# A change to a kernel

A Trainium2 kernel in raw Bass. Each change is traced through the code before it is run; then its result is given, and at the end why.

## The inputs

From the reference program:

~~~python
kernel_name = 'mk_sandwich_d1_jaxref_r4_43bb7a'
~~~

The reference program's inputs, by name, type and shape:

~~~text
L0_attn_x: float32 [2, 4096, 256]
L0_attn_Wq: float32 [256, 256]
L0_attn_bq: float32 [256]
L0_attn_Wk: float32 [256, 256]
L0_attn_bk: float32 [256]
L0_attn_Wv: float32 [256, 256]
L0_attn_bv: float32 [256]
L0_attn_Wo: float32 [256, 256]
L0_attn_bo: float32 [256]
L0_ffn_k0: bool [512, 1024]
L0_ffn_k1: bool [1024, 1024]
L0_ffn_k2: bool [1024, 256]
L0_ffn_s0: float32 []
L0_ffn_s1: float32 []
L0_ffn_s2: float32 []
~~~

## The kernel

This version passes the check below. Parts that the changes do not touch are left out, as marked.

~~~python
from contextlib import ExitStack
import numpy as np
import concourse.bass as bass
from concourse import mybir
F32 = mybir.dt.float32
F32R = mybir.dt.float32r
F16 = mybir.dt.float16
U8 = mybir.dt.uint8
U32 = mybir.dt.uint32
ALU = mybir.AluOpType
ACT = mybir.ActivationFunctionType
P = 128
B, L, E = 2, 4096, 256
HEADS = 16
HD = E // HEADS
F = 1024
T = 4
CH = T * P
NB = L // CH
NCH = B * NB
KE = E // P
KF = F // P
G = 4
GW = E // G
VW = P + 1
# ... lines 26 to 28 left out
OUT_SCALE = 8.0 / H1_SCALE
def shape_tables():
# ... lines 31 to 37 stand in the diff
    mask = (r // HD == c // HD).astype(np.float32)
    return rows, cols, ident, mask
def build(nc, x, wq_t, wkv_t, wo_t, bq, bkv, bo, k0, k1, k2, scales, rows_d, cols_d, ident_d, mask_d, out):
    ctx = ExitStack()
    with ctx:
        def sb(name, shape, dt=F32):
            return ctx.enter_context(nc.sbuf_tensor(name, shape, dt))
        def sem(name):
            return ctx.enter_context(nc.semaphore(name))
# ... lines 47 to 53 left out
        wkv_hi = sb("wkv_hi", [P, KE, 2 * E], F32R)
        wkv_lo = sb("wkv_lo", [P, KE, 2 * E], F32R)
# ... lines 56 to 58 left out
        bkv_row = sb("bkv_row", [P, 2 * E])
# ... lines 60 to 67 left out
        ocs = sb("ocs", [P, 3])
        xa = sb("xa", [P, T, E])
        xn = sb("xn", [P, T, E])
        xt_hi = sb("xt_hi", [P, KE, CH], F32R)
        xt_lo = sb("xt_lo", [P, KE, CH], F32R)
        q_all = sb("q_all", [P, KE, L])
        kv = sb("kv", [P, 2, 2 * E])
# ... lines 75 to 89 left out
        x1n = sb("x1n", [P, T, E])
        ob = sb("ob", [P, T, E])
# ... lines 92 to 106 left out
        k2_u8 = h1_lo[:].bitcast(U8).rearrange("p k c -> p (k c)")[:, 4 * F:4 * F + KF * E].rearrange(
            "p (k f) -> p k f", k=KF)
        w0_half = h2_hi[:].rearrange("p k c -> p (k c)").rearrange("p (k f) -> p k f", k=4)
        class Norm:
# ... lines 111 to 117 stand in the diff
                self.nmr = sb(name + "_nmr", [P, T])
# ... lines 119 to 125 stand in the diff
                self.s_nmr = sem(name + "_nmr_done")
        ln_a, ln_o, ln_2, ln_f = Norm("ln_a"), Norm("ln_o"), Norm("ln_2"), Norm("ln_f")
        def bank(name):
            return ctx.enter_context(nc.psum_tensor(name, [P, 512], F32))
        acc = [bank("acc0"), bank("acc1")]
# ... lines 131 to 136 stand in the diff
        s_xr = sem("xr_loaded")
        s_rows = sem("pos_rows_loaded")
        s_free = sem("fo_free")
# ... lines 140 to 147 left out
        s_xn = sem("xn_ready")
        s_xtp = sem("xt_in_psum")
        s_xth = sem("xt_hi_ready")
        s_xtl = sem("xt_lo_ready")
        s_qp = sem("q_in_psum")
        s_q = sem("q_kept")
        s_kvp = sem("kv_in_psum")
        s_kv = sem("kv_biased")
        s_hi = sem("kv_hi_ready")
        s_lo = sem("kv_lo_ready")
        s_pc = sem("pos_in_v")
        s_acc = sem("acc_step_done")
        s_accz = sem("acc_closed")
        s_sum = sem("kv_sum_ready")
# ... lines 162 to 164 left out
        s_kvl = sem("kvt_lo_ready")
        s_qs = sem("q_sin_ready")
        s_qc = sem("q_cos_ready")
        s_qh = sem("qsc_hi_ready")
        s_ql = sem("qsc_lo_ready")
        s_atp = sem("att_in_psum")
# ... lines 171 to 175 left out
        s_op = sem("o_in_psum")
        s_ob = sem("o_biased")
        s_on = sem("o_normed")
        s_x1n = sem("x1n_ready")
        s_x1 = sem("x1_kept")
        s_xn2 = sem("xn2_ready")
        s_x2p = sem("x2_in_psum")
        s_x2h = sem("x2_hi_ready")
        s_x2l = sem("x2_lo_ready")
# ... lines 185 to 187 left out
        s_yp = sem("y_in_psum")
        s_fc = sem("f_scale_ready")
        s_fo = sem("f_normed")
# ... lines 191 to 196 stand in the diff
        block = ctx.enter_context(nc.Block())
        @block.sync
        def _(sp):
            def load_x(a):
# ... lines 201 to 219 stand in the diff
            sp.dma_start(wkv_f, wkv_t.rearrange("(k p) f -> p k f", p=P)).then_inc(s_first, 16)
            sp.dma_start(wq_f, wq_t.rearrange("(k p) f -> p k f", p=P)).then_inc(s_first, 16)
            sp.dma_start(wo_f, wo_t.rearrange("(k p) f -> p k f", p=P)).then_inc(s_first, 16)
            sp.dma_start(bq_col[:], bq.rearrange("(k p) -> p k", p=P), allow_slow_non_contiguous=True).then_inc(s_first, 16)
# ... lines 224 to 230 left out
            sp.dma_start(k0_u8.bitcast(U32), k0.rearrange("(k p) f -> p k f", p=P)).then_inc(s_late, 16)
            half = KF // 2
            sp.dma_start(k1_u8[:, 0:half].bitcast(U32), k1[0:half * P].rearrange("(k p) f -> p k f", p=P)).then_inc(s_late, 16)
# ... lines 234 to 255 stand in the diff
        def _(pe):
            def mm(dst, lhs, rhs, start, stop):
                return nc.tensor.matmul(dst, lhs, rhs, start=start, stop=stop)
            def passes(dst, pairs, acc_open=False):
                last = None
                n = 0
                for (lh, ll), (rh, rl) in pairs:
                    for u, v in ((lh, rh), (lh, rl), (ll, rh)):
                        last = mm(dst, u, v, n == 0 and not acc_open, n == 3 * len(pairs) - 1 and not acc_open)
                        n += 1
                return last
            def transpose_x(a):
                pe.wait_ge(s_xn, a * T + T)
                for h in range(KE):
                    for t in range(T):
                        last = nc.tensor.transpose(wp[h][:, t * P:(t + 1) * P], xn[:, t, h * P:(h + 1) * P], ident[:])
                    last.then_inc(s_xtp, 1)
            def project_q(a):
                pe.wait_ge(s_xtl, a * KE + KE)
                for h in range(KE):
# ... lines 276 to 288 stand in the diff
                pe.wait_ge(s_pc, (a * T + t + 1) * 2)
                b = t % 2
                for h in range(KE):
                    m = slice(h * P, (h + 1) * P)
                    last = passes(acc[h][:, 0:2 * VW], [((k_hi[:, b, m], k_lo[:, b, m]),
# ... lines 294 to 299 left out
            def close_acc():
                for h in range(KE):
                    last = mm(acc[h][:, 0:2 * VW], zero_l[:], wkv_hi[:, 0, 0:2 * VW], False, True)
                last.then_inc(s_accz, 1)
            def attend(c, g):
                pe.wait_ge(s_ql, c * G + g + 1)
                if g >= 2:
                    pe.wait_ge(s_att, c * G + g - 1)
                passes(wp[g % 2][:], [((kvt_hi[:, g, :], kvt_lo[:, g, :]), (qsc_hi[:, g, :], qsc_lo[:, g, :]))]
                       ).then_inc(s_atp, 1)
# ... lines 310 to 318 left out
            def transpose_x2(c):
                pe.wait_ge(s_xn2, c * T + T)
                for h in range(KE):
                    for t in range(T):
                        last = nc.tensor.transpose(wp[h][:, t * P:(t + 1) * P], ob[:, t, h * P:(h + 1) * P], ident[:])
                    last.then_inc(s_x2p, 1)
# ... lines 325 to 333 left out
            def layer0(f):
                pe.wait_ge(s_x2l, f * KE + KE)
                for j in range(KF):
                    hidden(f, j, w0, x2_hi, x2_lo, KE)
            def layer1(f, j):
                if j == 0:
                    pe.wait_ge(s_hl, f * 2 * KF + KF)
                hidden(f, KF + j, w1, h1_hi, h1_lo, KF)
            def layer2(f, t):
# ... lines 343 to 345 left out
                dst = yp[t // 2][:, (t % 2) * E:(t % 2 + 1) * E]
                for k in range(KF):
                    mm(dst, h2_hi[:, k, m], w2[:, k, :], k == 0, False)
                    last = mm(dst, h2_lo[:, k, m], w2[:, k, :], False, k == KF - 1)
# ... lines 350 to 352 left out
            pe.wait_ge(s_wlo, 3)
            pe.wait_ge(s_zero, 1)
# ... lines 355 to 464 stand in the diff
                layer2(f, t)
        @block.scalar
        def _(act):
            def std(ln, n, scale=1.0 / E):
# ... lines 469 to 474 stand in the diff
                    nc.scalar.activation(xt_hi[:, h, :], wp[h][:], ACT.Copy).then_inc(s_xth, 1)
            def keep_q(a, pos):
                for h in range(KE):
                    act.wait_ge(s_qp, a * KE + h + 1)
                    nc.scalar.activation(q_all[:, h, bass.ds(pos * CH, CH)], wp[h][:], ACT.Relu,
                                         bias=bq_col[:, h:h + 1]).then_inc(s_q, 1)
            def split_kv(a, t, pos):
# ... lines 482 to 487 left out
                for s in range(2):
                    at = pos_cols[:, bass.ds(pos, 1), t, s:s + 1].rearrange("p o s -> p (o s)")
                    nc.scalar.activation(v_hi[:, b, :, s, 0:P], v, ACT.Copy, scale=at).then_inc(s_hi, 1)
            def split_q(c):
                for g in range(G):
# ... lines 493 to 503 stand in the diff
                    act.wait_ge(s_x2p, c * KE + h + 1)
                    nc.scalar.activation(x2_hi[:, h, :], wp[h][:], ACT.Copy).then_inc(s_x2h, 1)
            def hidden(f, n):
                act.wait_ge(s_hp, f * 2 * KF + n + 1)
                dst = (h1_hi if n < KF else h2_hi)[:, n % KF, :]
                nc.scalar.activation(dst, ffp[n % 2][:], ACT.Relu).then_inc(s_hh, 1)
            def layer0(f):
                for n in range(KF):
# ... lines 512 to 519 stand in the diff
                act.wait_ge(s_free, f * 16 + 16)
                for t in range(T):
                    nc.scalar.activation(fo[:, t, :], yp[t // 2][:, (t % 2) * E:(t % 2 + 1) * E], ACT.Identity,
                                         bias=ln_f.nmr[:, t:t + 1], scale=ln_f.std[:, t:t + 1]).then_inc(s_fo, 1)
            act.sem_inc(s_free, 16)
            act.wait_ge(s_zero, 2)
# ... lines 526 to 623 stand in the diff
        @block.vector
        def _(dve):
# ... lines 626 to 673 stand in the diff
                low(k_lo[:, b, :], kv[:, b, 0:E], k_hi[:, b, :].bitcast(F32), ALU.max).then_inc(s_lo, 1)
                v = kv[:, b, E:2 * E].rearrange("p (h c) -> p h c", h=KE)
                for s in range(2):
                    at = pos_cols[:, bass.ds(pos, 1), t, s:s + 1].rearrange("p o s -> p (o s)")
                    low(v_lo[:, b, :, s, 0:P], v, v_hi[:, b, :, s, 0:P].bitcast(F32), ALU.mult, at
                        ).then_inc(s_lo, 1)
            def head_matrices(b):
# ... lines 681 to 685 left out
                for g in range(G):
                    r0, h = (g % 2) * GW, g // 2
                    src = slice(r0, r0 + GW)
                    num = slice(r0, r0 + GW)
                    dn = slice(GW - r0, 2 * GW - r0)
                    for s in range(2):
                        o0 = r0 if s == 0 else GW - r0
                        dst = slice(o0, o0 + GW)
                        nc.vector.tensor_tensor(kvt[dst, g, num], kv_sum[src, h, s, r0:r0 + GW], mask[src, :],
                                                ALU.mult).then_inc(s_kvt, 1)
# ... lines 696 to 708 stand in the diff
                                            q_all[r0:r0 + GW, g // 2, bass.ds(pos * CH, CH)],
                                            pos_rows[r0:r0 + GW, 1, :], ALU.mult).then_inc(s_qc, 1)
            def split_q(c):
                for g in range(G):
                    dve.wait_ge(s_qh, c * G + g + 1)
                    nc.vector.tensor_tensor(qsc_lo[:, g, :], qsc[:, g, :], qsc_hi[:, g, :].bitcast(F32),
                                            ALU.subtract).then_inc(s_ql, 1)
            def divide(c, k):
# ... lines 717 to 724 left out
                for g in (2 * k, 2 * k + 1):
                    r0 = (g % 2) * GW
                    nc.vector.tensor_tensor(att[r0:r0 + GW, k, :], wp[g % 2][r0:r0 + GW, :], att[r0:r0 + GW, k, :],
                                            ALU.mult).then_inc(s_att, 1)
            def split_att(c, k):
                dve.wait_ge(s_ath, c * KE + k + 1)
# ... lines 731 to 752 stand in the diff
                    nc.vector.tensor_tensor(x2_lo[:, h, :], wp[h][:], x2_hi[:, h, :], ALU.subtract
                                            ).then_inc(s_x2l, 1)
            def hidden(f, n):
                dve.wait_ge(s_hh, f * 2 * KF + n + 1)
                hi, lo = (h1_hi, h1_lo) if n < KF else (h2_hi, h2_lo)
                low(lo[:, n % KF, :], ffp[n % 2][:], hi[:, n % KF, :], ALU.max).then_inc(s_hl, 1)
# ... lines 759 to 777 stand in the diff
            nc.vector.tensor_tensor(pos_lo[:], pos_cols[:], pos_hi[:].bitcast(F32), ALU.subtract).then_inc(s_poslo, 1)
            for n, (lo, full, hi) in enumerate(((wkv_lo, wkv_f, wkv_hi), (wq_lo, wq_f, wq_hi))):
# ... lines 780 to 797 left out
            dve.wait_ge(s_sc, 7)
            nc.vector.scalar_tensor_tensor(out=ocs[:, 2:3], in0=ocs[:, 1:2], scalar=1.0 / E, in1=ocs[:, 1:2],
# ... lines 800 to 962 stand in the diff
            pool.wait_ge(s_w0h, 1)
            nc.gpsimd.tensor_tensor(w0[:], w0_half[:, 0:KE], w0_half[:, KE:2 * KE], ALU.subtract).then_inc(s_ffw, 1)
            nc.gpsimd.tensor_scalar(w1[:], k1_u8, ksc[:, 0:1], ksc[:, 1:2], ALU.mult, ALU.add).then_inc(s_ffw, 1)
            nc.gpsimd.tensor_scalar(w2[:], k2_u8, 2.0, -1.0, ALU.mult, ALU.add).then_inc(s_ffw, 1)
# ... lines 967 to 988 stand in the diff
    import concourse.bacc as bacc
# ... lines 990 to 992 left out
    def rows(*v):
# ... lines 994 to 1019 left out
~~~

## The check

Each version is built for the chip and then run in the instruction-level simulator with its race detector on. The run must end, and the outputs must be finite and agree with the reference within bounds. A version can fail by a data race, a semaphore race, a deadlock, NaN or inf, wrong values, a read of memory that it has not written, or a refusal by the build. The simulator fills memory that was never written with NaN and refuses most reads of bytes that still belong to an earlier tile. The race detector takes semaphore waits and drains, with what follows from them, as order. Queue order serves between TensorE's matmuls and transposes, except in the row-tile case below; on another engine it does not order a compute instruction's write after an earlier compute instruction's read, whatever the distance. It also counts as data races, when nothing orders them, two engines on one PSUM bank and 32-partition quadrant, reads included; two matmuls from different row tiles of one tiling mode into one bank and quadrant; and two Pool instructions in which different Q7 cores both read or both write the same 16 partitions, the cores being counted from each operand's start partition. A wait on an engine's compute instruction covers its earlier compute instructions. Most reads of SBUF or PSUM bytes last written under another tensor's name are refused, padding included.

## Change 1, to the kernel above

~~~diff
--- before.py
+++ after.py
@@ -31,7 +31,7 @@
     idx = (np.float32(np.pi / 2) * np.arange(1, L + 1, dtype=np.float32) / np.float32(L)).astype(np.float32)
     sc = np.stack([np.sin(idx), np.cos(idx)]).astype(np.float32)
     by = sc.reshape(2, NB, P, T)
-    rows = np.ascontiguousarray(by.transpose(1, 0, 3, 2)).reshape(NB, 2 * CH)
+    rows = np.tile(by.transpose(1, 0, 3, 2).reshape(NB, 2 * CH), (B, 1))
     cols = np.ascontiguousarray(by.transpose(2, 1, 3, 0)).reshape(P, NB * T * 2)
     ident = np.eye(P, dtype=np.float32)
     r, c = np.arange(P)[:, None] % GW, np.arange(GW)[None, :]
@@ -111,7 +111,6 @@
             def __init__(self, name):
                 self.stats = sb(name + "_stats", [P, T, 6])
                 self.d = sb(name + "_d", [P, 4, T])
-                self.mean = sb(name + "_mean", [P, T])
                 self.var = sb(name + "_var", [P, T])
                 self.std = sb(name + "_std", [P, T])
                 self.rstd = sb(name + "_rstd", [P, T])
@@ -119,7 +118,6 @@
                 self.s_stats = sem(name + "_stats_done")
                 self.s_d = sem(name + "_d_done")
                 self.s_d2 = sem(name + "_d2_done")
-                self.s_mean = sem(name + "_mean_done")
                 self.s_var = sem(name + "_var_done")
                 self.s_std = sem(name + "_std_done")
                 self.s_rstd = sem(name + "_rstd_done")
@@ -131,6 +129,7 @@
         ffp = [bank("ffp0"), bank("ffp1")]
         yp = [bank("yp0"), bank("yp1")]
         wp = [bank("wp0"), bank("wp1")]
+        wide = [ffp[0], ffp[1], yp[0], yp[1]]
         s_first = sem("first_loads")
         s_late = sem("late_loads")
         s_xa = sem("xa_loaded")
@@ -191,6 +190,9 @@
         s_out = sem("out_ready")
         x_c = x.rearrange("(c p t) e -> c p (t e)", p=P, t=T)
         out_c = out.rearrange("(c p t) e -> c p (t e)", p=P, t=T)
+        def after(eng, s, count):
+            if not isinstance(count, int) or count > 0:
+                eng.wait_ge(s, count)
         def pick(ap, i):
             return ap[bass.ds(i, 1)].rearrange("o p f -> (o p) f")
         FIRST_LOADS, LATE_LOADS = 8, 9
@@ -201,19 +203,18 @@
                 src = pick(x_c, a)
                 sp.wait_ge(s_xn, a * T)
                 sp.dma_start(xa[:].rearrange("p t e -> p (t e)"), src).then_inc(s_xa, 16)
-            def load_rows(c, pos):
-                src = rows_d[bass.ds(pos, 1), :].to_broadcast([P, 2 * CH])
-                sp.wait_ge(s_qs, c * G)
-                sp.wait_ge(s_qc, c * G)
+            def load_rows(c):
+                src = rows_d[bass.ds(c, 1), :].to_broadcast([P, 2 * CH])
+                after(sp, s_qs, c * G)
+                after(sp, s_qc, c * G)
                 sp.dma_start(pos_rows[:].rearrange("p s c -> p (s c)"), src).then_inc(s_rows, 16)
             def load_xr(c):
                 src = pick(x_c, c)
-                sp.wait_ge(s_x1, c)
-                sp.wait_ge(s_xn2, c * T)
+                after(sp, s_x1, c)
                 sp.dma_start(x1n[:].rearrange("p t e -> p (t e)"), src).then_inc(s_xr, 16)
             def store(f):
                 dst = pick(out_c, f)
-                sp.wait_ge(s_out, f + 1)
+                sp.wait_ge(s_out, f + 2)
                 sp.dma_start(dst, fo[:].rearrange("p t e -> p (t e)")).then_inc(s_free, 16)
             sp.dma_start(xa[:].rearrange("p t e -> p (t e)"), x_c[0]).then_inc(s_xa, 16)
             sp.dma_start(ident[:], ident_d).then_inc(s_first, 16)
@@ -234,22 +235,23 @@
             sp.dma_start(k1_u8[:, half:KF].bitcast(U32), k1[half * P:F].rearrange("(k p) f -> p k f", p=P)).then_inc(s_late, 16)
             sp.dma_start(k2_u8[:, 0:half].bitcast(U32), k2[0:half * P].rearrange("(k p) f -> p k f", p=P)).then_inc(s_late, 16)
             sp.dma_start(k2_u8[:, half:KF].bitcast(U32), k2[half * P:F].rearrange("(k p) f -> p k f", p=P)).then_inc(s_late, 16)
-            load_rows(0, 0)
+            load_rows(0)
             load_xr(0)
             with sp.Fori(1, NB + 1) as a:
                 load_x(a)
-            with sp.Fori(0, NB - 1) as f:
-                load_rows(f + 1, f + 1)
+            load_rows(1)
+            load_x(NB + 1)
+            with sp.Fori(0, NB - 2) as f:
+                load_x(f + (NB + 2))
                 load_xr(f + 1)
-                load_x(f + (NB + 1))
+                load_rows(f + 2)
                 store(f)
-            load_rows(NB, 0)
-            load_xr(NB)
-            store(NB - 1)
-            with sp.Fori(NB, NCH - 1) as f:
-                load_rows(f + 1, f - (NB - 1))
+            with sp.Fori(NB - 2, NCH - 2) as f:
                 load_xr(f + 1)
+                load_rows(f + 2)
                 store(f)
+            load_xr(NCH - 1)
+            store(NCH - 2)
             store(NCH - 1)
             sp.wait_ge(s_free, 16 * (NCH + 1))
         @block.tensor
@@ -276,13 +278,11 @@
                     m = slice(h * P, (h + 1) * P)
                     passes(wp[h][:], [((wq_hi[:, k, m], wq_lo[:, k, m]), (xt_hi[:, k, :], xt_lo[:, k, :]))
                                       for k in range(KE)]).then_inc(s_qp, 1)
-            def project_kv(a, t):
-                if t < 2:
-                    pe.wait_ge(s_q, a * KE + t + 1)
-                else:
-                    pe.wait_ge(s_kv, a * T + t - 1)
+            def project_kv(a, t, banks):
+                if t >= len(banks):
+                    pe.wait_ge(s_kv, a * T + t - len(banks) + 1)
                 m = slice(t * P, (t + 1) * P)
-                passes(wp[t % 2][:], [((xt_hi[:, k, m], xt_lo[:, k, m]), (wkv_hi[:, k, :], wkv_lo[:, k, :]))
+                passes(banks[t % len(banks)][:], [((xt_hi[:, k, m], xt_lo[:, k, m]), (wkv_hi[:, k, :], wkv_lo[:, k, :]))
                                       for k in range(KE)]).then_inc(s_kvp, 1)
             def sum_kv(a, t):
                 pe.wait_ge(s_lo, (a * T + t + 1) * 3)
@@ -355,110 +355,97 @@
             open_acc()
             with pe.Fori(0, NB) as a:
                 project_q(a)
-                project_kv(a, 0)
-                project_kv(a, 1)
-                sum_kv(a, 0)
-                project_kv(a, 2)
-                sum_kv(a, 1)
-                project_kv(a, 3)
-                pe.wait_ge(s_kv, a * T + T)
+                for t in range(T):
+                    project_kv(a, t, wide)
+                pe.wait_ge(s_q, a * KE + KE)
                 transpose_x(a + 1)
-                sum_kv(a, 2)
-                sum_kv(a, 3)
+                for t in range(T):
+                    sum_kv(a, t)
             close_acc()
-            pe.wait_ge(s_sum, KE)
+            project_q(NB)
+            for t in range(T):
+                project_kv(NB, t, wide)
+            pe.wait_ge(s_q, NB * KE + KE)
+            pe.wait_ge(s_kvl, 1)
+            attend(0, 0)
+            attend(0, 1)
             open_acc()
-            pe.wait_ge(s_xtl, NB * KE + KE)
-            pe.wait_ge(s_kvl, 1)
-            for g in range(G):
-                attend(0, g)
+            attend(0, 2)
+            attend(0, 3)
+            sum_kv(NB, 0)
+            sum_kv(NB, 1)
             project_o(0)
+            sum_kv(NB, 2)
+            sum_kv(NB, 3)
+            pe.wait_ge(s_ob, 2)
+            transpose_x(NB + 1)
+            pe.wait_ge(s_xtl, (NB + 1) * KE + KE)
             transpose_x2(0)
             pe.wait_ge(s_ffw, 3)
-            with pe.Fori(0, NB - 1) as f:
-                c, a = f + 1, f + NB
-                layer0(f)
-                pe.wait_ge(s_x2l, f * KE + KE)
+            layer0(0)
+            def both(f, last):
+                c, a = f + 1, f + (NB + 1)
                 attend(c, 0)
                 attend(c, 1)
                 layer1(f, 0)
+                project_kv(a, 0, yp)
+                project_kv(a, 1, yp)
+                layer1(f, 1)
                 attend(c, 2)
                 attend(c, 3)
-                layer1(f, 1)
+                sum_kv(a, 0)
+                project_kv(a, 2, yp)
+                layer1(f, 2)
+                sum_kv(a, 1)
+                project_kv(a, 3, yp)
+                layer1(f, 3)
                 project_o(c)
-                layer1(f, 2)
+                sum_kv(a, 2)
+                layer1(f, 4)
+                sum_kv(a, 3)
+                layer1(f, 5)
                 pe.wait_ge(s_ob, c * 2 + 2)
                 project_q(a)
-                layer1(f, 3)
-                project_kv(a, 0)
-                project_kv(a, 1)
-                layer1(f, 4)
-                sum_kv(a, 0)
-                project_kv(a, 2)
-                layer1(f, 5)
-                sum_kv(a, 1)
-                project_kv(a, 3)
                 layer1(f, 6)
-                sum_kv(a, 2)
+                layer1(f, 7)
+                pe.wait_ge(s_q, a * KE + KE)
+                transpose_x2(c)
                 pe.wait_ge(s_kv, a * T + T)
-                transpose_x2(c)
-                layer1(f, 7)
-                sum_kv(a, 3)
                 layer2(f, 0)
-                pe.wait_ge(s_x2l, c * KE + KE)
-                transpose_x(a + 1)
                 layer2(f, 1)
+                if not last:
+                    pe.wait_ge(s_x2l, c * KE + KE)
+                    transpose_x(a + 1)
+                else:
+                    close_acc()
                 layer2(f, 2)
                 layer2(f, 3)
-            f = NB - 1
-            c, a = NB, NCH - 1
-            layer0(f)
-            project_q(a)
-            project_kv(a, 0)
-            project_kv(a, 1)
-            layer1(f, 0)
-            sum_kv(a, 0)
-            project_kv(a, 2)
-            layer1(f, 1)
-            sum_kv(a, 1)
-            project_kv(a, 3)
-            layer1(f, 2)
-            sum_kv(a, 2)
-            sum_kv(a, 3)
-            close_acc()
-            for j in range(3, KF):
-                layer1(f, j)
-                if j == 4:
-                    pe.wait_ge(s_kvl, 2)
-                    pe.wait_ge(s_kv, NCH * T)
-                    attend(c, 0)
-                    attend(c, 1)
-                if j == 5:
-                    attend(c, 2)
-                    attend(c, 3)
-                if j == 7:
-                    project_o(c)
-            for t in range(T):
-                layer2(f, t)
-            transpose_x2(c)
-            with pe.Fori(NB, NCH - 1) as f:
+                layer0(f + 1)
+            def ff_at(f):
                 c = f + 1
-                layer0(f)
                 attend(c, 0)
                 attend(c, 1)
                 layer1(f, 0)
+                layer1(f, 1)
                 attend(c, 2)
                 attend(c, 3)
-                layer1(f, 1)
+                layer1(f, 2)
+                layer1(f, 3)
                 project_o(c)
-                for j in range(2, 7):
+                for j in range(4, KF):
                     layer1(f, j)
+                layer2(f, 0)
                 transpose_x2(c)
-                layer1(f, 7)
-                for t in range(T):
+                for t in range(1, T):
                     layer2(f, t)
+                layer0(f + 1)
+            with pe.Fori(0, NB - 2) as f:
+                both(f, False)
+            both(NB - 2, True)
+            pe.wait_ge(s_kvl, 2)
+            with pe.Fori(NB - 1, NCH - 1) as f:
+                ff_at(f)
             f = NCH - 1
-            layer0(f)
             for j in range(KF):
                 layer1(f, j)
             for t in range(T):
@@ -469,6 +456,14 @@
                 act.wait_ge(ln.s_var, n + 1)
                 nc.scalar.activation(ln.std[:], ln.var[:], ACT.Sqrt, bias=eps_col[:], scale=scale
                                      ).then_inc(ln.s_std, 1)
+            def norm(ln, n, dst, src, done):
+                act.wait_ge(ln.s_nmr, n + 1)
+                for t in range(T):
+                    nc.scalar.activation(dst[:, t, :], src[:, t, :], ACT.Identity, bias=ln.nmr[:, t:t + 1],
+                                         scale=ln.rstd[:, t:t + 1]).then_inc(done, 1)
+            def norm_x(a):
+                after(act, s_xtp, a * KE)
+                norm(ln_a, a, xn, xa, s_xn)
             def split_x(a):
                 for h in range(KE):
                     act.wait_ge(s_xtp, a * KE + h + 1)
@@ -493,11 +488,11 @@
                     act.wait_ge(s_qs, c * G + g + 1)
                     act.wait_ge(s_qc, c * G + g + 1)
                     if g == 0:
-                        act.wait_ge(s_atp, c * G)
+                        after(act, s_atp, c * G)
                     nc.scalar.activation(qsc_hi[:, g, :], qsc[:, g, :], ACT.Copy).then_inc(s_qh, 1)
             def split_att(c, k):
                 act.wait_ge(s_att, c * G + 2 * k + 2)
-                act.wait_ge(s_op, c * 2)
+                after(act, s_op, c * 2)
                 nc.scalar.activation(att_hi[:, k, :], att[:, k, :], ACT.Copy).then_inc(s_ath, 1)
             def split_x2(c):
                 for h in range(KE):
@@ -512,8 +507,7 @@
                     hidden(f, n)
             def keep_x1(f):
                 act.wait_ge(s_x1n, f + 1)
-                if isinstance(f, int) and f == NCH - 1:
-                    act.wait_ge(s_out, f)
+                act.wait_ge(s_out, f + 1)
                 nc.scalar.copy(x1[:], x1n[:]).then_inc(s_x1, 1)
             def norm_y(f):
                 act.wait_ge(ln_f.s_nmr, f + 1)
@@ -526,98 +520,99 @@
             act.wait_ge(s_first, 16 * FIRST_LOADS)
             std(ln_a, 0)
             nc.scalar.activation(wkv_hi[:], wkv_f, ACT.Copy).then_inc(s_whi, 1)
+            norm_x(0)
             nc.scalar.activation(wq_hi[:], wq_f, ACT.Copy).then_inc(s_whi, 1)
             split_x(0)
             nc.scalar.activation(wo_hi[:], wo_f, ACT.Copy).then_inc(s_whi, 1)
             with act.Fori(0, NB) as a:
                 keep_q(a, a)
-                split_kv(a, 0, a)
-                split_kv(a, 1, a)
                 std(ln_a, a + 1)
-                split_kv(a, 2, a)
-                split_kv(a, 3, a)
+                norm_x(a + 1)
+                for t in range(T):
+                    split_kv(a, t, a)
                 split_x(a + 1)
             split_q(0)
+            keep_q(NB, 0)
+            split_kv(NB, 0, 0)
+            split_kv(NB, 1, 0)
             split_att(0, 0)
+            split_kv(NB, 2, 0)
             split_att(0, 1)
+            split_kv(NB, 3, 0)
+            std(ln_a, NB + 1)
+            norm_x(NB + 1)
             std(ln_o, 0)
+            norm(ln_o, 0, ob, ob, s_on)
+            split_x(NB + 1)
+            split_q(1)
             std(ln_2, 0)
+            norm(ln_2, 0, ob, x1n, s_xn2)
             split_x2(0)
-            with act.Fori(0, NB - 1) as f:
-                c, a, pos = f + 1, f + NB, f
-                layer0(f)
-                split_q(c)
+            layer0(0)
+            def both(f, pos, last):
+                c, a = f + 1, f + (NB + 1)
+                keep_x1(f)
+                hidden(f, 8)
+                split_att(c, 0)
+                split_kv(a, 0, pos)
+                split_kv(a, 1, pos)
+                hidden(f, 9)
+                hidden(f, 10)
+                split_kv(a, 2, pos)
+                split_att(c, 1)
+                split_kv(a, 3, pos)
+                hidden(f, 11)
+                if not last:
+                    std(ln_a, a + 1)
+                    norm_x(a + 1)
+                std(ln_o, c)
+                norm(ln_o, c, ob, ob, s_on)
+                hidden(f, 12)
+                hidden(f, 13)
+                keep_q(a, pos)
+                std(ln_2, c)
+                norm(ln_2, c, ob, x1n, s_xn2)
+                hidden(f, 14)
+                split_q(c + 1)
+                hidden(f, 15)
+                split_x2(c)
+                if not last:
+                    split_x(a + 1)
+                layer0(f + 1)
+                std(ln_f, f, ocs[:, 2:3])
+                norm_y(f)
+            def ff_at(f, next_q):
+                c = f + 1
                 keep_x1(f)
                 hidden(f, 8)
                 split_att(c, 0)
                 hidden(f, 9)
+                hidden(f, 10)
                 split_att(c, 1)
-                hidden(f, 10)
+                hidden(f, 11)
                 std(ln_o, c)
-                keep_q(a, pos)
-                hidden(f, 11)
-                split_kv(a, 0, pos)
+                norm(ln_o, c, ob, ob, s_on)
                 hidden(f, 12)
-                split_kv(a, 1, pos)
+                hidden(f, 13)
                 std(ln_2, c)
-                std(ln_a, a + 1)
-                hidden(f, 13)
-                split_kv(a, 2, pos)
+                norm(ln_2, c, ob, x1n, s_xn2)
                 hidden(f, 14)
-                split_kv(a, 3, pos)
+                if next_q:
+                    split_q(c + 1)
+                hidden(f, 15)
                 split_x2(c)
-                hidden(f, 15)
-                split_x(a + 1)
+                layer0(f + 1)
                 std(ln_f, f, ocs[:, 2:3])
                 norm_y(f)
-            f = NB - 1
-            c, a, pos = NB, NCH - 1, NB - 1
-            layer0(f)
-            keep_q(a, pos)
-            split_kv(a, 0, pos)
-            hidden(f, 8)
-            split_kv(a, 1, pos)
-            hidden(f, 9)
-            split_kv(a, 2, pos)
-            split_kv(a, 3, pos)
-            hidden(f, 10)
-            hidden(f, 11)
-            split_q(c)
-            keep_x1(f)
-            hidden(f, 12)
-            split_att(c, 0)
-            hidden(f, 13)
-            split_att(c, 1)
-            hidden(f, 14)
-            hidden(f, 15)
-            std(ln_o, c)
-            std(ln_2, c)
-            std(ln_f, f, ocs[:, 2:3])
-            norm_y(f)
-            split_x2(c)
-            with act.Fori(NB, NCH - 1) as f:
-                c = f + 1
-                layer0(f)
-                split_q(c)
-                keep_x1(f)
-                hidden(f, 8)
-                split_att(c, 0)
-                hidden(f, 9)
-                split_att(c, 1)
-                hidden(f, 10)
-                std(ln_o, c)
-                hidden(f, 11)
-                hidden(f, 12)
-                std(ln_2, c)
-                hidden(f, 13)
-                hidden(f, 14)
-                split_x2(c)
-                hidden(f, 15)
-                std(ln_f, f, ocs[:, 2:3])
-                norm_y(f)
+            with act.Fori(0, NB - 2) as f:
+                both(f, f + 1, False)
+            both(NB - 2, NB - 1, True)
+            with act.Fori(NB - 1, NCH - 2) as f:
+                ff_at(f, True)
+            ff_at(NCH - 2, False)
             f = NCH - 1
             keep_x1(f)
-            for n in range(2 * KF):
+            for n in range(KF, 2 * KF):
                 hidden(f, n)
             std(ln_f, f, ocs[:, 2:3])
             norm_y(f)
@@ -626,48 +621,48 @@
             def low(dst, src, hi, sign_op=None, scalar=0.0):
                 return nc.vector.scalar_tensor_tensor(out=dst, in0=src, scalar=scalar, in1=hi,
                                                       op0=sign_op, op1=ALU.subtract)
-            def stats(ln, n, tiles, free=None):
-                for t in range(T):
-                    if free is not None:
-                        free(t)
+            def moments(ln, tiles, ts=range(T)):
+                for t in ts:
                     nc.vector.bn_stats(ln.stats[:, t, :], tiles[t]).then_inc(ln.s_stats, 1)
+            def variance(ln, n):
                 dve.wait_ge(ln.s_stats, n * T + T)
                 even, odd = ln.stats[:, :, 1], ln.stats[:, :, 4]
                 nc.vector.tensor_tensor(ln.d[:, 1, :], even, odd, ALU.subtract).then_inc(ln.s_d, 1)
-                nc.vector.tensor_tensor(ln.d[:, 0, :], even, odd, ALU.add).then_inc(ln.s_d, 1)
                 nc.vector.tensor_tensor(ln.d[:, 2, :], ln.stats[:, :, 2], ln.stats[:, :, 5], ALU.add
                                         ).then_inc(ln.s_d, 1)
+                nc.vector.tensor_tensor(ln.d[:, 0, :], even, odd, ALU.add).then_inc(ln.s_d, 1)
                 dve.wait_ge(ln.s_d, n * 3 + 3)
                 nc.vector.tensor_tensor(ln.d[:, 3, :], ln.d[:, 1, :], ln.d[:, 1, :], ALU.mult).then_inc(ln.s_d2, 1)
-                nc.vector.tensor_scalar(ln.mean[:], ln.d[:, 0, :], 0.5, None, ALU.mult).then_inc(ln.s_mean, 1)
                 dve.wait_ge(ln.s_d2, n + 1)
                 nc.vector.scalar_tensor_tensor(out=ln.var[:], in0=ln.d[:, 3, :], scalar=E / 4.0, in1=ln.d[:, 2, :],
                                                op0=ALU.mult, op1=ALU.add).then_inc(ln.s_var, 1)
+            def stats(ln, n, tiles):
+                moments(ln, tiles)
+                variance(ln, n)
             def rstd(ln, n):
                 dve.wait_ge(ln.s_std, n + 1)
                 nc.vector.reciprocal(ln.rstd[:], ln.std[:]).then_inc(ln.s_rstd, 1)
                 dve.wait_ge(ln.s_rstd, n + 1)
-                dve.wait_ge(ln.s_mean, n + 1)
-            def norm_tiles(ln, dst, src, done):
-                for t in range(T):
-                    nc.vector.tensor_scalar(dst[:, t, :], src[:, t, :], ln.mean[:, t:t + 1], ln.rstd[:, t:t + 1],
-                                            ALU.subtract, ALU.mult).then_inc(done, 1)
+            def shift(ln, n, by):
+                nc.vector.scalar_tensor_tensor(out=ln.nmr[:], in0=ln.d[:, 0, :], scalar=-0.5, in1=by,
+                                               op0=ALU.mult, op1=ALU.mult).then_inc(ln.s_nmr, 1)
+            def scale_shift(ln, n):
+                rstd(ln, n)
+                shift(ln, n, ln.rstd[:])
             def norm_x_stats(a):
                 dve.wait_ge(s_xa, a * 16 + 16)
                 stats(ln_a, a, [xa[:, t, :] for t in range(T)])
-            def norm_x(a):
-                rstd(ln_a, a)
-                dve.wait_ge(s_xtp, a * KE)
-                norm_tiles(ln_a, xn, xa, s_xn)
             def split_x(a):
                 for h in range(KE):
                     dve.wait_ge(s_xth, a * KE + h + 1)
                     nc.vector.tensor_tensor(xt_lo[:, h, :], wp[h][:], xt_hi[:, h, :].bitcast(F32), ALU.subtract
                                             ).then_inc(s_xtl, 1)
-            def bias_kv(a, t):
+            def bias_kv(a, t, banks):
                 b = t % 2
+                if t >= 2:
+                    dve.wait_ge(s_lo, (a * T + t - 1) * 3)
                 dve.wait_ge(s_kvp, a * T + t + 1)
-                nc.vector.tensor_tensor(kv[:, b, :], wp[b][:], bkv_row[:], ALU.add).then_inc(s_kv, 1)
+                nc.vector.tensor_tensor(kv[:, b, :], banks[t % len(banks)][:], bkv_row[:], ALU.add).then_inc(s_kv, 1)
             def split_kv(a, t, pos):
                 b = t % 2
                 dve.wait_ge(s_hi, (a * T + t + 1) * 3)
@@ -696,13 +691,13 @@
                         nc.vector.tensor_scalar(kvt[dst, g, dn], mask[src, :], kv_sum[src, h, s, P:P + 1], None,
                                                 ALU.mult).then_inc(s_kvt, 1)
                 dve.wait_ge(s_kvt, (b + 1) * 4 * G)
-                dve.wait_ge(s_atp, b * NB * G)
+                after(dve, s_atp, b * NB * G)
                 nc.vector.tensor_copy(kvt_hi[:], kvt[:]).then_inc(s_kvh, 1)
                 dve.wait_ge(s_kvh, b + 1)
                 nc.vector.tensor_tensor(kvt_lo[:], kvt[:], kvt_hi[:].bitcast(F32), ALU.subtract).then_inc(s_kvl, 1)
             def q_cos(c, pos):
                 dve.wait_ge(s_rows, c * 16 + 16)
-                dve.wait_ge(s_ql, c * G)
+                after(dve, s_ql, c * G)
                 for g in range(G):
                     r0 = (g % 2) * GW
                     nc.vector.tensor_tensor(qsc[GW - r0:2 * GW - r0, g, :],
@@ -731,22 +726,16 @@
                 nc.vector.tensor_tensor(att_lo[:, k, :], att[:, k, :], att_hi[:, k, :].bitcast(F32),
                                         ALU.subtract).then_inc(s_atl, 1)
             def bias_o(c):
-                dve.wait_ge(s_x2p, c * KE)
+                after(dve, s_x2p, c * KE)
                 for i in range(2):
                     dve.wait_ge(s_op, c * 2 + i + 1)
                     nc.vector.tensor_tensor(ob[:, 2 * i:2 * i + 2, :], wp[i][:].rearrange("p (t e) -> p t e", t=2),
                                             bo_row[:].rearrange("p (o e) -> p o e", o=1).to_broadcast([P, 2, E]), ALU.add).then_inc(s_ob, 1)
                 dve.wait_ge(s_ob, c * 2 + 2)
                 stats(ln_o, c, [ob[:, t, :] for t in range(T)])
-            def norm_o(c):
-                rstd(ln_o, c)
-                norm_tiles(ln_o, ob, ob, s_on)
             def stats_x1(c):
                 dve.wait_ge(s_x1n, c + 1)
                 stats(ln_2, c, [x1n[:, t, :] for t in range(T)])
-            def norm_x1(c):
-                rstd(ln_2, c)
-                norm_tiles(ln_2, ob, x1n, s_xn2)
             def split_x2(c):
                 for h in range(KE):
                     dve.wait_ge(s_x2h, c * KE + h + 1)
@@ -759,19 +748,19 @@
             def layer0(f):
                 for n in range(KF):
                     hidden(f, n)
-            def stats_y(f):
-                stats(ln_f, f, [yp[t // 2][:, (t % 2) * E:(t % 2 + 1) * E] for t in range(T)],
-                      lambda t: dve.wait_ge(s_yp, f * T + (t | 1) + 1))
-            def norm_y(f):
+            y_tiles = [yp[t // 2][:, (t % 2) * E:(t % 2 + 1) * E] for t in range(T)]
+            def moments_y(f, i):
+                dve.wait_ge(s_yp, f * T + 2 * i + 2)
+                moments(ln_f, y_tiles, (2 * i, 2 * i + 1))
+            def scale_shift_y(f):
                 rstd(ln_f, f)
                 nc.vector.tensor_scalar(ln_f.std[:], ln_f.rstd[:], ocs[:, 1:2], None, ALU.mult).then_inc(s_fc, 1)
                 dve.wait_ge(s_fc, f + 1)
-                nc.vector.scalar_tensor_tensor(out=ln_f.nmr[:], in0=ln_f.mean[:], scalar=-1.0, in1=ln_f.std[:],
-                                               op0=ALU.mult, op1=ALU.mult).then_inc(ln_f.s_nmr, 1)
+                shift(ln_f, f, ln_f.std[:])
             nc.vector.memset(zero_l[:].bitcast(U32), 0).then_inc(s_zero, 1)
             nc.vector.memset(eps_col[:], EPS_LN).then_inc(s_zero, 1)
             norm_x_stats(0)
-            norm_x(0)
+            scale_shift(ln_a, 0)
             dve.wait_ge(s_first, 16 * FIRST_LOADS)
             nc.vector.tensor_copy(pos_hi[:], pos_cols[:]).then_inc(s_poshi, 1)
             dve.wait_ge(s_poshi, 1)
@@ -800,163 +789,161 @@
                                            op0=ALU.mult, op1=ALU.mult).then_inc(s_sc, 1)
             dve.wait_ge(s_sc, 8)
             with dve.Fori(0, NB) as a:
-                bias_kv(a, 0)
-                bias_kv(a, 1)
+                norm_x_stats(a + 1)
+                bias_kv(a, 0, wide)
+                scale_shift(ln_a, a + 1)
+                bias_kv(a, 1, wide)
                 split_kv(a, 0, a)
-                norm_x_stats(a + 1)
-                bias_kv(a, 2)
+                bias_kv(a, 2, wide)
                 split_kv(a, 1, a)
-                norm_x(a + 1)
-                bias_kv(a, 3)
+                bias_kv(a, 3, wide)
                 split_kv(a, 2, a)
                 split_kv(a, 3, a)
                 split_x(a + 1)
             q_cos(0, 0)
+            split_q(0)
             head_matrices(0)
-            split_q(0)
+            bias_kv(NB, 0, wide)
+            bias_kv(NB, 1, wide)
+            split_kv(NB, 0, 0)
             divide(0, 0)
+            bias_kv(NB, 2, wide)
+            split_kv(NB, 1, 0)
             divide(0, 1)
             split_att(0, 0)
             split_att(0, 1)
+            bias_kv(NB, 3, wide)
+            split_kv(NB, 2, 0)
+            split_kv(NB, 3, 0)
+            norm_x_stats(NB + 1)
+            scale_shift(ln_a, NB + 1)
             bias_o(0)
-            norm_o(0)
+            scale_shift(ln_o, 0)
+            q_cos(1, 1)
+            split_x(NB + 1)
             stats_x1(0)
-            norm_x1(0)
+            scale_shift(ln_2, 0)
+            split_q(1)
             split_x2(0)
-            with dve.Fori(0, NB - 1) as f:
-                c, a, pos = f + 1, f + NB, f
-                q_cos(c, c)
-                layer0(f)
-                split_q(c)
+            layer0(0)
+            def both(f, pos, pos_q, last):
+                c, a = f + 1, f + (NB + 1)
                 divide(c, 0)
                 hidden(f, 8)
+                bias_kv(a, 0, yp)
+                bias_kv(a, 1, yp)
+                split_kv(a, 0, pos)
+                hidden(f, 9)
+                split_kv(a, 1, pos)
+                split_att(c, 0)
                 divide(c, 1)
-                split_att(c, 0)
-                hidden(f, 9)
+                bias_kv(a, 2, yp)
+                hidden(f, 10)
+                split_kv(a, 2, pos)
                 split_att(c, 1)
-                hidden(f, 10)
+                bias_kv(a, 3, yp)
+                split_kv(a, 3, pos)
+                hidden(f, 11)
+                if not last:
+                    norm_x_stats(a + 1)
+                    scale_shift(ln_a, a + 1)
                 bias_o(c)
-                norm_o(c)
-                hidden(f, 11)
-                bias_kv(a, 0)
-                bias_kv(a, 1)
-                split_kv(a, 0, pos)
+                scale_shift(ln_o, c)
                 hidden(f, 12)
+                q_cos(c + 1, pos_q)
+                hidden(f, 13)
                 stats_x1(c)
-                bias_kv(a, 2)
-                norm_x1(c)
-                split_kv(a, 1, pos)
-                norm_x_stats(a + 1)
-                hidden(f, 13)
-                bias_kv(a, 3)
-                split_kv(a, 2, pos)
-                norm_x(a + 1)
+                scale_shift(ln_2, c)
                 hidden(f, 14)
-                split_kv(a, 3, pos)
+                split_q(c + 1)
+                hidden(f, 15)
                 split_x2(c)
-                hidden(f, 15)
-                split_x(a + 1)
-                stats_y(f)
-                norm_y(f)
-            f = NB - 1
-            c, a, pos = NB, NCH - 1, NB - 1
-            layer0(f)
-            bias_kv(a, 0)
-            bias_kv(a, 1)
-            split_kv(a, 0, pos)
-            hidden(f, 8)
-            bias_kv(a, 2)
-            split_kv(a, 1, pos)
-            hidden(f, 9)
-            bias_kv(a, 3)
-            split_kv(a, 2, pos)
-            split_kv(a, 3, pos)
-            hidden(f, 10)
-            q_cos(c, 0)
-            hidden(f, 11)
-            head_matrices(1)
-            split_q(c)
-            hidden(f, 12)
-            divide(c, 0)
-            hidden(f, 13)
-            divide(c, 1)
-            split_att(c, 0)
-            hidden(f, 14)
-            split_att(c, 1)
-            hidden(f, 15)
-            bias_o(c)
-            norm_o(c)
-            stats_x1(c)
-            norm_x1(c)
-            stats_y(f)
-            norm_y(f)
-            split_x2(c)
-            with dve.Fori(NB, NCH - 1) as f:
+                moments_y(f, 0)
+                if not last:
+                    split_x(a + 1)
+                hidden(f + 1, 0)
+                moments_y(f, 1)
+                for n in range(1, KF):
+                    hidden(f + 1, n)
+                variance(ln_f, f)
+                scale_shift_y(f)
+            def ff_at(f, pos_q):
                 c = f + 1
-                q_cos(c, f - (NB - 1))
-                layer0(f)
-                split_q(c)
                 divide(c, 0)
                 hidden(f, 8)
+                hidden(f, 9)
+                split_att(c, 0)
                 divide(c, 1)
-                split_att(c, 0)
-                hidden(f, 9)
+                hidden(f, 10)
                 split_att(c, 1)
-                hidden(f, 10)
+                hidden(f, 11)
                 bias_o(c)
-                norm_o(c)
-                hidden(f, 11)
+                scale_shift(ln_o, c)
                 hidden(f, 12)
+                if pos_q is not None:
+                    q_cos(c + 1, pos_q)
+                hidden(f, 13)
                 stats_x1(c)
-                norm_x1(c)
-                hidden(f, 13)
+                scale_shift(ln_2, c)
                 hidden(f, 14)
+                if pos_q is not None:
+                    split_q(c + 1)
+                hidden(f, 15)
                 split_x2(c)
-                hidden(f, 15)
-                stats_y(f)
-                norm_y(f)
+                moments_y(f, 0)
+                hidden(f + 1, 0)
+                moments_y(f, 1)
+                for n in range(1, KF):
+                    hidden(f + 1, n)
+                variance(ln_f, f)
+                scale_shift_y(f)
+            with dve.Fori(0, NB - 2) as f:
+                both(f, f + 1, f + 2, False)
+            both(NB - 2, NB - 1, 0, True)
+            head_matrices(1)
+            with dve.Fori(NB - 1, NCH - 2) as f:
+                ff_at(f, f - (NB - 2))
+            ff_at(NCH - 2, None)
             f = NCH - 1
-            for n in range(2 * KF):
+            for n in range(KF, 2 * KF):
                 hidden(f, n)
-            stats_y(f)
-            norm_y(f)
+            moments_y(f, 0)
+            moments_y(f, 1)
+            variance(ln_f, f)
+            scale_shift_y(f)
         @block.gpsimd
         def _(pool):
-            def pos_in_v(a, pos):
-                for t in range(T):
+            def pos_in_v(a, pos, ts=range(T)):
+                for t in ts:
                     b = t % 2
-                    if t < 2:
-                        pool.wait_ge(s_acc, a * T)
-                    else:
-                        pool.wait_ge(s_acc, a * T + t - 1)
+                    after(pool, s_acc, a * T if t < 2 else a * T + t - 1)
                     here = (slice(None), bass.ds(pos, 1), t, slice(None))
                     whole = pos_cols[here].to_broadcast([P, KE, 2])
                     for v, other in ((v_hi, pos_lo), (v_lo, pos_hi)):
                         part = other[:].bitcast(F32)[here].to_broadcast([P, KE, 2])
                         nc.gpsimd.tensor_tensor(v[:, b, :, :, P], whole, part, ALU.subtract).then_inc(s_pc, 1)
-            def q_sin(c, pos, steps_of_a):
-                if steps_of_a is not None:
-                    pool.wait_ge(s_pc, steps_of_a * 2 * T)
+            def q_sin(c, pos, steps):
+                if steps is not None:
+                    pool.wait_ge(s_pc, steps * 2)
                 pool.wait_ge(s_rows, c * 16 + 16)
                 pool.wait_ge(s_q, c * KE + KE)
-                pool.wait_ge(s_ql, c * G)
+                after(pool, s_ql, c * G)
                 for g in range(G):
                     r0 = (g % 2) * GW
-                    if g > 0:
-                        pool.wait_ge(s_qs, c * G + g)
                     nc.gpsimd.tensor_tensor(qsc[r0:r0 + GW, g, :], q_all[r0:r0 + GW, g // 2, bass.ds(pos * CH, CH)],
                                             pos_rows[r0:r0 + GW, 0, :], ALU.mult).then_inc(s_qs, 1)
+                    pool.wait_ge(s_qs, c * G + g + 1)
             def add_x(c):
                 pool.wait_ge(s_xr, c * 16 + 16)
-                pool.wait_ge(s_qs, c * G + G)
                 pool.wait_ge(s_on, c * T + T)
                 nc.gpsimd.tensor_tensor(x1n[:], ob[:], x1n[:], ALU.add).then_inc(s_x1n, 1)
             def add_x1(f):
                 pool.wait_ge(s_fo, f * T + T)
                 pool.wait_ge(s_x1, f + 1)
                 nc.gpsimd.tensor_tensor(fo[:], fo[:], x1[:], ALU.add).then_inc(s_out, 1)
-                pool.wait_ge(s_out, f + 1)
+                pool.wait_ge(s_out, f + 2)
             pool.wait_ge(s_poslo, 1)
+            pool.sem_inc(s_out, 1)
             pos_in_v(0, 0)
             pool.wait_ge(s_sc, 5)
             nc.gpsimd.tensor_scalar(w0_half, k0_u8, sgn[:, 0:1], 0.0, ALU.mult, ALU.add).then_inc(s_w0h, 1)
@@ -967,22 +954,26 @@
             with pool.Fori(1, NB) as a:
                 pos_in_v(a, a)
             pool.wait_ge(s_wlo, 3)
-            q_sin(0, 0, NB)
+            q_sin(0, 0, NB * T)
+            pos_in_v(NB, 0)
+            q_sin(1, 1, (NB + 1) * T)
             add_x(0)
-            with pool.Fori(0, NB - 1) as f:
-                q_sin(f + 1, f + 1, f + NB)
-                add_x(f + 1)
-                pos_in_v(f + NB, f)
+            def both(f, pos_q):
+                c, a = f + 1, f + (NB + 1)
+                pos_in_v(a, c, (0, 1))
+                q_sin(c + 1, pos_q, a * T + 2)
+                pos_in_v(a, c, (2, 3))
+                add_x(c)
                 add_x1(f)
-            f = NB - 1
-            pos_in_v(NCH - 1, NB - 1)
-            q_sin(NB, 0, NCH)
-            add_x(NB)
-            add_x1(f)
-            with pool.Fori(NB, NCH - 1) as f:
-                q_sin(f + 1, f - (NB - 1), None)
+            with pool.Fori(0, NB - 2) as f:
+                both(f, f + 2)
+            both(NB - 2, 0)
+            with pool.Fori(NB - 1, NCH - 2) as f:
+                q_sin(f + 2, f - (NB - 2), None)
                 add_x(f + 1)
                 add_x1(f)
+            add_x(NCH - 1)
+            add_x1(NCH - 2)
             add_x1(NCH - 1)
 def kernel(L0_attn_x, L0_attn_Wq, L0_attn_bq, L0_attn_Wk, L0_attn_bk, L0_attn_Wv, L0_attn_bv, L0_attn_Wo,
            L0_attn_bo, L0_ffn_k0, L0_ffn_k1, L0_ffn_k2, L0_ffn_s0, L0_ffn_s1, L0_ffn_s2):
~~~

### Trace

1. Hunks in order.
- Position rows become 16 rows (`np.tile`, B=2).
- `Norm` loses `mean` and `s_mean`; `wide` names ffp0, ffp1, yp0, yp1; `after` skips a wait for constant 0.
- SP: row, x and xr loads are reordered, and `store` waits for f + 2.
- PE: `project_kv` takes a bank list (`wide` or `yp`), and `both` and `ff_at` move `layer0(f + 1)` to the end of the trip.
- ACT: it gains `norm` for xn and ob, `keep_x1` waits for s_out f + 1, and `layer0(f + 1)` precedes `norm_y(f)`.
- DVE: moments and variance are split, nmr is made from d[:, 0], and `bias_kv` takes the bank list.
- Pool: it gains `sem_inc(s_out, 1)`, a split `pos_in_v`, and an earlier `q_sin`.

2. Constants: NB = 8, NCH = 16, T = 4, KE = 2, KF = 8, G = 4. Rows are loaded as 0, 1, then f+2 for f = 0..13, so 2..15. x is loaded as 0, 1..8, 9, then f+10 for f = 0..5, so 10..15. xr is 0, then 1..14, then 15. Stores are 0..15. All counts close. The lines that declare the DRAM shape of `rows_d` are left out.

3. Does s_out keep its meaning? The Pool `sem_inc` makes it 1, and add_x1(f) makes it f+2. `keep_x1(f)` waits for f+1, which means add_x1(f-1) has read x1. The first tensor increment needs s_x1 >= 1, so it cannot meet keep_x1(0)'s wait. `store(f)` waits for f+2. This is consistent.

4. Are the Norm buffers safe without `mean`? shift(n) reads d[:, 0], and variance(n+1) writes it on the same engine, so a covering wait is needed. For ln_a, nmr leads to ACT norm, s_xn, transpose and s_xth, which DVE awaits in `split_x`. ln_o goes through s_on, s_x1n and `stats_x1`. ln_2 goes through s_xn2, s_x2p and s_x2h. For ln_f, DVE awaits s_hh of hidden(f+1, 8), which ACT issues after norm_y(f). rstd and nmr are rewritten only after the next s_std, and ACT's std follows its old norm. All four close.

5. Is ob safe with ACT normalising in place? Pool reads ob after s_on, and ACT rewrites it only after ln_2's nmr, which follows `dve.wait_ge(s_x1n, c + 1)`. The next bias_o waits for `s_x2p`. x1n is reloaded after s_x1 = c, and ACT's norm(ln_2, c-1) comes earlier on its queue. That also closes.

6. The first PE loop has project_kv(a, 0..3) writing the four `wide` banks with no s_kv wait. `project_q(a)` waits for s_xtl = 2a+2, and DVE's split_x(a) comes after bias_kv(a-1, 3). At a = 1 that is s_xtl 4, after s_kv 4. wp is reused only after s_q = 2a+2. These are ordered.

7. Does the prologue stall? close_acc lets head_matrices(0) raise s_kvl to 1, then attend(0, 0) and attend(0, 1) run and divide(0, 0) frees attend(0, 2). sum_kv(8, 0) and sum_kv(8, 1) then free pos_in_v(8, 2) and pos_in_v(8, 3). `open_acc` follows s_kvl, the last increment in head_matrices. No cycle shows. Replacing q_all position 0 by keep_q(8, 0) follows ACT's split_q(0), which awaited s_qs and s_qc.

8. Pool cores: q_sin with r0 = 64 uses shifted cores. At f = 0, pos_in_v(9, c, (0, 1)) brings s_pc to (36+2)*2 = 76, and q_sin awaits `steps * 2` = 76. Each q_sin instruction is awaited afterwards. add_x1 is awaited by s_out f+2. That holds.

9. Now the yp banks in `both`. At trip f-1, PE runs layer2(f-1, 0..3) into yp0 and yp1, then layer0(f). At trip f it runs attend(c, 0), attend(c, 1), `layer1(f, 0)`, `project_kv(a, 0, yp)` and `project_kv(a, 1, yp)`. Who still reads yp? DVE reads it in moments_y(f-1, 0) and moments_y(f-1, 1), the latter just after hidden(f, 0). ACT reads it in norm_y(f-1), `nc.scalar.activation(fo[:, t, :], yp[t // 2]...`.

10. DVE's part: layer1(f, 0) waits for `s_hl, f * 2 * KF + KF`, which is hidden(f, 7) and later than both moments. At f = 1 the count is 24. The DVE reads are covered.

11. ACT's part, at f = 1. The ACT queue at the end of both(0) is `layer0(1)` (hidden(1, 0..7)), then `std(ln_f, 0, ...)`, then `norm_y(0)`. norm_y(0) waits for ln_f.s_nmr >= 1, which DVE raises in scale_shift_y(0), after its own hidden(1, 7) has raised s_hl to 24. So s_hl = 24 comes strictly before norm_y(0) can even start.

12. Does PE hold another wait? attend(2, 0) and attend(2, 1) wait for s_ql 9 and 10, from split_q(2) in the middle of both(0), and the s_att wait applies only for g >= 2. In `project_kv`, `if t >= len(banks)` is false for t = 0 and 1 with two banks, so it waits for nothing. s_hl 25 needs PE's own layer1(1, 0) and ACT's hidden(1, 8) after norm_y(0), but PE does not ask for it before project_kv(10, 0). A wait inside the unprinted body of PE `hidden` cannot be read. A bank-reuse wait for n = 8 would need only an earlier s_hl count, which step 11 places before norm_y(0).

13. So PE's write of all 512 columns of yp0 and yp1 at a = 10 and ACT's norm_y(0) reads of the same banks and quadrants have no order. The PSUM page of the Trainium skill says the hardware does not arbitrate a TensorE write against a ScalarE read in one bank and quadrant, and calls it a collision. After the write, norm_y may also take K/V projections as y. Trip f = 0 is clean because there is no earlier y. Trips 1 to 6 repeat the pattern. In the removed order, layer2 was the only writer of yp, after hidden steps that ACT ran behind norm_y.

14. Remaining places. project_kv(a, 2) and project_kv(a, 3) await s_kv 4a+1 and 4a+2. layer2(f, 0) follows `s_kv, a * T + T`. head_matrices(1) follows both(6) with close_acc, and PE awaits s_kvl 2 before chunk 8. In ff_at, yp is written next by layer2 after hidden steps behind norm_y(f-1), so it closes. q_all position f+1 is rewritten after split_q(f+1).

15. Weighing: no build refusal and no cycle appears in the printed lines. The first fault is the missing order between `norm_y(f - 1)` and `project_kv(a, 0, yp)`, from trip f = 1. The race detector should report it before any comparison of values. The doubt left is the unprinted PE `hidden` body. The forecast is a data race on PSUM.

Verdict before the run: it fails with a data race (chance of passing: 10 in 100).

### Result

The version failed with a data race.

~~~text
PsumBankConflict: PSUM bank conflict (core 0): Activation READ(yp0) and the earlier PE WRITE(yp0) both use PSUM bank 4, partitions 0-31, and nothing orders them: the earlier instruction is PE instruction #1066 and engine Activation is only synchronized with PE instructions through #1038.
Prior Instruction I-541 :  PE Matmult out=[dt.float32@yp0_set:[[512, 128], [1, 512]]] in=[dt.float32r@wkv_hi_set+512:[[1024, 128], [1, 512]], dt.float32r@xt_lo_set+512:[[1024, 128], [1, 128]]] start_tensor_calc=False stop_tensor_calc=True tile_size=(128, 128) tile_position=(0, 0)  update:S[kv_in_psum]++1
Current Instruction I-2397 : ACT Activation wait:S[fo_free]>=R[Activation_tmp_2394] out=[dt.float32@fo_set:[[1024, 128], [1, 256]]] in=[dt.float32@yp0_set:[[512, 128], [1, 256]], dt.float32@ln_f_nmr_set:[[4, 128], [1, 1]], dt.float32@ln_f_std_set:[[4, 128], [1, 1]], 0] func=ActivationFunctionType.Identity  update:S[f_normed]++1
~~~

## Trying a fix

Steps 9 to 13 of the trace found this fault. The Activation READ(yp0) is `norm_y(0)`, and PE instruction #1066, which updates `kv_in_psum`, is the `project_kv(a, 0, yp)` write of trip f = 1. Activation is ordered only through #1038. PE must await the old y reads.

~~~diff
--- before.py
+++ after.py
@@ -389,4 +389,5 @@
                 attend(c, 1)
                 layer1(f, 0)
+                pe.wait_ge(s_fo, f * T)
                 project_kv(a, 0, yp)
                 project_kv(a, 1, yp)
~~~

`norm_y(f - 1)` brings s_fo to f * T, so one wait covers yp0 and yp1 for all four projections. The next increments follow `layer2(f, ...)`, hence the wait, also at f = 0 with count 0. No cycle shows: `norm_y(f - 1)` needs layer0(f), DVE's scale_shift_y(f - 1) and store(f - 2), all ahead of this point. `ff_at` closes through hidden steps. The risk left is a second fault in later trips that the first one hid. Chance of passing: 84 in 100.

The patched version passed the check.

The run confirms that awaiting `s_fo` at `f * T` orders the pair and that no deadlock or later fault shows; the patched version was not run on a chip. It cures the fault, since the count is reached only when `norm_y(f - 1)` has read yp. It gives up the overlap of `project_kv(a, 0, yp)` with that read. Running ACT's `norm_y(f)` ahead of `layer0(f + 1)` would also need DVE's `scale_shift_y(f)` moved forward.

## Why change 1 failed

The deciding rule is in the check: TensorE and ScalarE on one PSUM bank and quadrant need an order, reads included. The Trainium skill's PSUM page agrees. A chip could raise the collision or give wrong values, depending on timing. Before the change, K/V projections went to wp, and ACT ran `norm_y(f - 1)` ahead of `layer0(f)`, so PE's waits on later hidden steps covered yp.

The trace in hindsight. The forecast of the data race was right, and steps 11 to 13 decided it. The recounts hold: `s_hl` 24 at f = 1, `s_pc` 76 at a = 9, the row, x and xr loads each reaching 15, and affected trips 1 to 6.

The result settles step 12's doubt: no wait in PE's unprinted `hidden` body orders the pair. Step 4's closure for ln_a rests on omitted lines at the start, since DVE's `split_x(0)` is not printed; step 7's count for `sum_kv` also rests on an unprinted increment. The patched version leaves both places unchanged and passes.

To carry over. When a change gives a PSUM bank a new writer or moves one of its readers later in an engine's queue, list every read of the bank's old contents and check that an order reaches from each of them to the next write, directly or through other engines, and not only from the reads on the engine that the writer already waits for.
